# A change to a kernel

A Trainium2 kernel in raw Bass. Each change is traced through the code before it is run; then its result is given, and at the end why.

## The inputs

From the reference program:

~~~python
kernel_name = 'mk_gnn_resnorm_d1_gnn_r32_e8a216'
_drawn_inputs = setup_inputs
def setup_inputs(seed: int=0):
    np.random.seed(seed)
    _w = jnp.asarray
    def _rec_inputs():
        import jax
        import jax.numpy as jnp
        _gk = jax.random.key(seed)
        x = -0.0005121 + 1.001 * jax.random.normal(jax.random.fold_in(_gk, 1), (3125, 64), jnp.float32)
        _s = jax.random.randint(jax.random.fold_in(_gk, 2), (25000,), 0, 3125, jnp.int32)
        _d = jax.random.randint(jax.random.fold_in(_gk, 3), (25000,), 0, 3125, jnp.int32)
        _loop = jnp.arange(3125, dtype=jnp.int32)
        src = jnp.concatenate([_s, _d, _loop])
        dst = jnp.concatenate([_d, _s, _loop])
        _o = jnp.argsort(dst, stable=True)
        src = src[_o]
        dst = dst[_o]
        edge_weight1 = jax.random.uniform(jax.random.fold_in(_gk, 12), (53125, 1), jnp.float32, 0.0, 0.999999)
        return (x, src, dst, edge_weight1)
    x, src, dst, edge_weight1 = _rec_inputs()
    def _L0_gnn_setup():
        import jax, jax.numpy as jnp
        import numpy as np
        N_NODES = 50000
        N_EDGES = 25000
        NODE_NF = 64
        HIDDEN_NF = 128
        def _linear_params(key, fan_in, fan_out):
            kw, kb = jax.random.split(key)
            bound = 1.0 / np.sqrt(fan_in)
            W = jax.random.uniform(kw, (fan_in, fan_out), minval=-bound, maxval=bound, dtype=jnp.float32)
            b = jax.random.uniform(kb, (fan_out,), minval=-bound, maxval=bound, dtype=jnp.float32)
            return (W, b)
        key = jax.random.key(seed)
        ks = jax.random.split(key, 8)
        h = jax.random.normal(ks[0], (N_NODES, NODE_NF), dtype=jnp.float32)
        row = jax.random.randint(ks[1], (N_EDGES,), 0, N_NODES)
        col = jax.random.randint(ks[2], (N_EDGES,), 0, N_NODES)
        dist = jax.random.uniform(ks[3], (N_EDGES, 1), dtype=jnp.float32)
        eW1, eb1 = _linear_params(ks[4], 2 * NODE_NF + 1, HIDDEN_NF)
        eW2, eb2 = _linear_params(ks[5], HIDDEN_NF, HIDDEN_NF)
        nW1, nb1 = _linear_params(ks[6], HIDDEN_NF + NODE_NF, HIDDEN_NF)
        nW2, nb2 = _linear_params(ks[7], HIDDEN_NF, NODE_NF)
        return {'h': h, 'row': row, 'col': col, 'dist': dist, 'eW1': eW1, 'eb1': eb1, 'eW2': eW2, 'eb2': eb2, 'nW1': nW1, 'nb1': nb1, 'nW2': nW2, 'nb2': nb2}
    _L0_gnn_all = _L0_gnn_setup()
    _L0_gnn_in = {k: v for k, v in _L0_gnn_all.items() if k in ('eW1', 'eb1', 'eW2', 'eb2', 'nW1', 'nb1', 'nW2', 'nb2')}
    del _L0_gnn_all
    return {'x': x, 'src': src, 'dst': dst, 'edge_weight1': edge_weight1, 'L0_gnn_eW1': _L0_gnn_in['eW1'], 'L0_gnn_eb1': _L0_gnn_in['eb1'], 'L0_gnn_eW2': _L0_gnn_in['eW2'], 'L0_gnn_eb2': _L0_gnn_in['eb2'], 'L0_gnn_nW1': _L0_gnn_in['nW1'], 'L0_gnn_nb1': _L0_gnn_in['nb1'], 'L0_gnn_nW2': _L0_gnn_in['nW2'], 'L0_gnn_nb2': _L0_gnn_in['nb2']}
def setup_inputs(seed=0):
    import zlib
    import numpy as np
    out = dict(_drawn_inputs(seed))
    spreads = {}
    factors = {'edge_weight1': 39.441, 'L0_gnn_nb1': 4.257}
    for name, (base, spread) in spreads.items():
        noise = np.random.default_rng([zlib.crc32(name.encode()), seed]).standard_normal(out[name].shape)
        drawn = base * np.exp(spread * noise) if base else spread * noise
        out[name] = jnp.asarray(drawn.astype(out[name].dtype))
    for name, factor in factors.items():
        out[name] = (out[name] * factor).astype(out[name].dtype)
    return out
~~~

## The kernel

This version passes the check below. Parts that the changes do not touch are left out, as marked.

~~~python
from contextlib import ExitStack
import concourse.bass as bass
from concourse import mybir
F32 = mybir.dt.float32
BF16 = mybir.dt.bfloat16
I32 = mybir.dt.int32
ALU = mybir.AluOpType
ACT = mybir.ActivationFunctionType
AX = mybir.AxisListType
ENG = mybir.EngineType
NODES, NF, HID = 3125, 64, 128
EDGES = 53125
LO = 125
WIN = NODES // LO
EP = 125
ECOL = EDGES // EP
SLOT = 128
GT = 4
SPLITS = 3
EPS = 1e-5
ROUND = 1.5 * 2.0 ** 23
LOAD = [50, 30, 40, 42, 54, 52, 52, 52, 53]
CHUNKS = len(LOAD)
COL0 = [sum(LOAD[:k]) for k in range(CHUNKS)]
EVEN = [n + n % 2 for n in LOAD]
LEFT = WIN * (SLOT - 1)
def full_tiles(k):
    n = (EP * LOAD[k] + (LEFT if k else 0)) // SLOT
    return n + 1 - n % 2
FULL = [full_tiles(k) for k in range(CHUNKS)]
COLS = [n + WIN for n in FULL]
SURE = [-(-(EP * sum(LOAD[:k + 1]) - LEFT) // SLOT) for k in range(CHUNKS)]
FLUSH = EDGES // SLOT
TILES = FLUSH + WIN
GROUPS = TILES // GT
TABLE = 512
CMAX, NMAX, BATCH = max(COLS), max(EVEN), 6
V = 4
MERGED = 4
HALF = WIN // 2 + 1
WSPLIT = [(0, HALF), (HALF, WIN)]
RING = 6
HOT_RING = 5
SORTS = 3
TURNED = 3
ENC = 8192
TAG = 1 << 29
assert sum(LOAD) == ECOL and TILES % GT == 0 and all(n % 2 == 0 for n in LOAD[:-1]) and V * CMAX <= 512
assert all(EP * COL0[k] // SLOT + FULL[k] <= TABLE for k in range(CHUNKS)) and EP * max(LOAD) + SLOT <= 8000
def chunk_of(g):
    for k in range(CHUNKS):
        if GT * (g + 1) <= SURE[k]:
            return k
    return CHUNKS - 1
def batches(k):
    return [(a, min(BATCH, LOAD[k] - a)) for a in range(0, LOAD[k], BATCH)]
MATCH, SCAN, TOTAL, OFFSET, SUM, SLOTS, DEST, WINDOW, SORT, READ, CARRY, CLOSE, ENCODE, NODES_OF, NODE_X, RESIDUAL, CARRIED = (
    "match", "scan", "total", "offset", "sum", "slots", "dest", "window", "sort", "read", "carry", "close", "encode",
    "nodes_of", "node_x", "residual", "carried")
VECTOR, TENSOR = {}, {}
def at(table, step, *parts):
    table.setdefault(step, []).extend(parts)
def sorts(k, hots, steps):
    for i, (v, t) in enumerate(zip(hots, steps)):
        at(VECTOR, v, (SORT, k, i))
        at(TENSOR, t, (SORT, k, i))
        HOT_STEP.append(v)
    assert len(hots) == len(steps) == len(batches(k))
HOT_STEP = [-1] * len(batches(0))
# ... lines 70 to 131 left out
CODED = {0: (0, COL0[1]), 1: (COL0[1], COL0[2]), 2: (COL0[2], COL0[3]), 3: (COL0[3], ECOL)}
CODED_STEP = {5: 2, 12: 3}
CARRY_AT = {s + 1: k for s, parts in TENSOR.items() for name, k, i in parts if name == CARRY}
SORT_STEP = [-1] * len(batches(0)) + [s for s in sorted(TENSOR) for name, k, i in TENSOR[s] if name == SORT]
SIGNALLED = [n for n, s in enumerate(SORT_STEP) if s < 0 or n + SORTS < len(HOT_STEP) and HOT_STEP[n + SORTS] < s + 2]
BAT0 = [sum(len(batches(j)) for j in range(k)) for k in range(CHUNKS)]
FLUSH_GROUP = FLUSH // GT
TIGHT = FLUSH_GROUP - 4
SPANS = [(max(0, GT * n - FLUSH % GT), GT * n + GT - FLUSH % GT) for n in range(TILES // GT - FLUSH_GROUP)]
assert SPANS[-1][1] == WIN
PAIRS = [(b, min(b + 2, WIN)) for b in range(0, WIN, 2)]
PAIR_SPANS = [(a, min(a + 4, len(PAIRS))) for a in range(0, len(PAIRS), 4)]
PARTS = [(s, b, min(b + 4, WIN)) for s in range(1, SPLITS) for b in range(0, WIN, 4)]
USE_PQ = len(PAIR_SPANS)
USE_PARTS = USE_PQ + len(PAIRS)
USES = USE_PARTS + len(PARTS)
def part_use(s, b1):
    if s == 0:
        return USE_PQ + (b1 + 1) // 2 - 1
    return USE_PARTS + PARTS.index((s, (b1 - 1) // 4 * 4, b1))
OUT_SPANS = [(0, SPANS[1][1])] + SPANS[2:]
OUTS = len(OUT_SPANS)
LAST_SPLIT = [(0, 13), (13, 21), (21, WIN)]
ACT_SQUARES = (1, 3)
SUMMED = (2, 4, 1, 3, 5)
ROWS = [(0, 112), (112, LO)]
def build(nc, x, src, dst, edge_weight, eW1, eb1, eW2, eb2, nW1, nb1, nW2, nb2, out):
    with ExitStack() as ctx:
        def sb(name, shape, dt=F32):
            return ctx.enter_context(nc.sbuf_tensor(name, shape, dt))
        def ps(name, shape, dt=F32):
            return ctx.enter_context(nc.psum_tensor(name, shape, dt))
        def sem(name):
            return ctx.enter_context(nc.semaphore(name))
        q_table = nc.dram_tensor("q_table", [NODES, HID], F32).ap()
# ... lines 167 to 169 left out
        iota_f = sb("iota_f", [128, 512])
# ... lines 171 to 175 left out
        four_p = sb("four_p", [128, 1])
        ident_f = sb("ident_f", [128, 128])
        ident_b = sb("ident_b", [128, 128], BF16)
        minus_b = sb("minus_b", [128, 128], BF16)
        pick_b = sb("pick_b", [SPLITS, SPLITS * SPLITS], BF16)
        before = sb("before", [128, 128])
        ones = sb("ones", [128, 128])
        ones3 = sb("ones3", [SPLITS, 128], BF16)
        w1_sb = sb("w1_sb", [2 * NF, 2, 2, HID])
        eb1_sb = sb("eb1_sb", [HID, 1])
        w2_sb = sb("w2_sb", [HID, HID])
        bw_in = sb("bw_in", [1, 2, HID])
        bw_part = sb("bw_part", [SPLITS, 2, SPLITS, HID], BF16)
        b2_rows = sb("b2_rows", [SPLITS, GT, HID], BF16)
        n1x_sb = sb("n1x_sb", [2 * NF, 2, HID])
        n1a_sb = sb("n1a_sb", [HID, HID])
        nb1_sb = sb("nb1_sb", [HID, 1])
# ... lines 193 to 207 left out
        win_b = sb("win_b", [EP, ECOL + 1], BF16)
# ... lines 209 to 217 left out
        total, run_end, run_prev, rank, carried, summed, rounded, tiles, tiles_upto, base = (
            sb(name, [EP, WIN]) for name in (
                "total", "run_end", "run_prev", "rank", "carried", "summed", "rounded", "tiles", "tiles_upto", "base"))
# ... lines 221 to 258 left out
        turn_ps = ps("turn_ps", [128, 512])
# ... lines 260 to 267 left out
        def bank_of(k):
            return k % 2 if k else 1
        one_ps = [t[0:EP, 511:512] for t in flat_ps]
        pre_ps = [ps(f"pre_ps{i}", [128, 512]) for i in range(2)]
        e_ps = [ps(f"e_ps{i}", [128, 512]) for i in range(2)]
        seg_ps = ps("seg_ps", [128, 512])
        y_banks = [e_ps[1], turn_ps, pre_ps[0], e_ps[0], turn_ps, pre_ps[0]]
        hid_banks = [flat_ps[0], flat_ps[1]] * 3 + [flat_ps[0]]
        work_ps = [pre_ps[0], pre_ps[1], e_ps[0], e_ps[1]]
        names = ("src_in src_rest_in dst_in w_landed x_in w1_in b2_in_sem w2_in nodes_in iotas_ready fills_ready zeros_ready "
                 "v_done ident_ready consts_ready agg_clear work_ready work_read wc_in "
                 "b2_ps_ready b2_copied q_stored enc_ready load_ready "
                 "totals_ready offsets_ready dest_ready dests_ready upto_ready window_ready window_read rest_ready restT_ready "
                 "to_ready hots_ready sort_mm sorted_ready index_ready sort_read w_split w_full w_parted "
                 "hot_ready w_placed hotT_ps_ready hotT_ready hot32_ready step_ready pre_ready h1_ready e_ready e2_ready seg_ready "
                 "agg_added agg_whole hx_ps_ready hx_ready x_centred hid_ps_ready hid_summed hid_ready y_ready y_read ln_var ln_squared ln_squares ln_sd ln_done ln_inverse ln_first out_stored").split()
        (src_in, src_rest_in, dst_in, w_landed, x_in, w1_in, b2_in_sem, w2_in, nodes_in, iotas_ready, fills_ready, zeros_ready,
         v_done, ident_ready, consts_ready, agg_clear, work_ready, work_read, wc_in,
         b2_ps_ready, b2_copied, q_stored, enc_ready, load_ready,
         totals_ready, offsets_ready, dest_ready, dests_ready, upto_ready, window_ready, window_read, rest_ready, restT_ready,
         to_ready, hots_ready, sort_mm, sorted_ready, index_ready, sort_read, w_split, w_full, w_parted,
         hot_ready, w_placed, hotT_ps_ready, hotT_ready, hot32_ready, step_ready, pre_ready, h1_ready, e_ready, e2_ready, seg_ready,
         agg_added, agg_whole, hx_ps_ready, hx_ready, x_centred, hid_ps_ready, hid_summed, hid_ready, y_ready, y_read, ln_var, ln_squared, ln_squares, ln_sd, ln_done, ln_inverse, ln_first, out_stored) = (
            sem(n) for n in names)
        rows_in = [sem(f"rows_in{i}") for i in range(RING)]
        HOTS = [2 if k < MERGED else 1 + V for k in range(CHUNKS) for _ in batches(k)]
        FILLS = 7
        def first_done(m):
            return (step_ready, m + 1) if m <= TIGHT else (pre_ready, m - TIGHT)
        def second_done(m):
            return (step_ready, m + 3) if m < TIGHT - 1 else (e_ready, m - TIGHT + 2)
        def seg_done(m):
            return (step_ready, m + 5) if m < TIGHT - 3 else (seg_ready, m - TIGHT + 4)
        def turn_done(g):
            return (hotT_ps_ready, g + 1) if g < 2 else (step_ready, g - 1) if g - 2 <= TIGHT else (hotT_ps_ready, g - TIGHT)
        def table(t, t0, n, width):
            flat = t[:].rearrange("p t e -> p (t e)")
            at = slice(t0 * width, (t0 + n) * width) if isinstance(t0, int) else bass.ds(t0 * width, n * width)
            return flat[:, at].rearrange("p (t e) -> p t e", e=width)
        def windows_of(t, n):
            b0, b1 = SPANS[n]
            return t[:, 0:(b1 - b0) * LO].rearrange("p (b l) -> p b l", b=b1 - b0)
        block = ctx.enter_context(nc.Block())
        @block.sync
        def _(sp):
            def load_nodes(c0, c1, landed):
                for a, b in ROWS:
                    sp.dma_start(src_i[a:b, c0:c1], src.rearrange("(p t) -> p t", p=EP)[a:b, c0:c1]).then_inc(landed, 16)
            load_nodes(*CODED[0], src_in)
            for a, b in ROWS:
                sp.dma_start(w_in[a:b, :], edge_weight.rearrange("(p t) o -> p (t o)", p=EP)[a:b, :]).then_inc(w_landed, 16)
            for a, b in ROWS:
                sp.dma_start(dst_i[a:b, :], dst.rearrange("(p t) -> p t", p=EP)[a:b, :]).then_inc(dst_in, 16)
            load_nodes(COL0[1], ECOL, src_rest_in)
            sp.dma_start(eb1_sb[:], eb1.rearrange("(f a) -> f a", a=1)).then_inc(w2_in, 16)
            sp.dma_start(bw_in[:, 0, :], eb2.rearrange("(a f) -> a f", a=1)).then_inc(b2_in_sem, 16)
            sp.dma_start(bw_in[:, 1, :], eW1[2 * NF:2 * NF + 1, :]).then_inc(b2_in_sem, 16)
            sp.dma_start(w2_sb[:], eW2).then_inc(w2_in, 16)
            for e in range(2):
                sp.dma_start(n1x_sb[NF * e:NF * e + NF, e, :], nW1[0:NF, :]).then_inc(nodes_in, 16)
            sp.dma_start(n1a_sb[:], nW1[NF:NF + HID, :]).then_inc(nodes_in, 16)
            sp.dma_start(nb1_sb[:], nb1.rearrange("(f a) -> f a", a=1)).then_inc(nodes_in, 16)
            sp.dma_start(n2_sb[:], nW2).then_inc(nodes_in, 16)
            sp.dma_start(nb2_sb[:], nb2.rearrange("(a f) -> a f", a=1).to_broadcast([LO, NF])).then_inc(nodes_in, 16)
            q_rows_out = q_table.rearrange("(p b) f -> p b f", b=WIN)
            for n0, n1 in ((0, 7), (7, len(PAIRS))):
                sp.wait_ge(work_read, USE_PQ + n1)
                b0, b1 = PAIRS[n0][0], PAIRS[n1 - 1][1]
                for a, b in ROWS:
                    sp.dma_start(q_rows_out[a:b, b0:b1, :], q_sb[a:b, b0:b1, :]).then_inc(q_stored, 16)
            sp.wait_ge(b2_copied, SPLITS)
            sp.dma_start(p_table[LO:128].rearrange("p b s f -> p b (s f)"),
                         bw_part[:, 1].rearrange("p s f -> p (s f)").unsqueeze(1).to_broadcast([SPLITS, WIN, SPLITS * HID])) \
                .then_inc(wc_in, 16)
            for i, (b0, b1) in enumerate(LAST_SPLIT):
                sp.wait_ge(*((ln_done, i) if i else (ln_first, 1)))
                for a, b in ROWS:
                    sp.dma_start(out.rearrange("(p b) f -> p b f", b=WIN)[a:b, b0:b1, :],
                                 yc[a:b, b0:b1, :]).then_inc(out_stored, 16)
            sp.wait_ge(out_stored, 32 * len(LAST_SPLIT))
        @block.scalar
        def _(act):
            A = nc.scalar
            for a, b in ROWS:
                act.dma_start(x_sb[a:b, :], x.rearrange("(p b) f -> p (b f)", b=WIN)[a:b, :]).then_inc(x_in, 16)
            for e in range(2):
                act.dma_start(w1_sb[NF * e:NF * e + NF, :, e, :],
                              eW1[0:2 * NF, :].rearrange("(q p) f -> p q f", q=2)).then_inc(w1_in, 16)
            def clear(t):
                A.activation(t[:], ones[:, 0:1].to_broadcast([HID, NODES]), ACT.Copy, scale=0.0).then_inc(agg_clear, 1)
            act.wait_ge(fills_ready, 1)
            clear(agg[0])
            def twice(values):
                return values.unsqueeze(2).to_broadcast([EP, values.shape[1], 2])
            def high(t, a, b):
                return t[:, a:b].bitcast(BF16).rearrange("p (c e) -> p c e", e=2)[:, :, 1]
            def load_twice(v, a, b):
                t = w_in if v == 0 else enc_i[:, v - 1, :]
                A.activation(load[:, a:b, v, :], twice(high(t, a, b)), ACT.Copy).then_inc(load_ready, 1)
            def load_coded(k):
                act.wait_ge(enc_ready, k + 1)
                for v in range(1, V):
                    load_twice(v, *CODED[k])
# ... lines 371 to 389 left out
            def starts(k):
                return nc.values_load_multi_w_load_instructions(
                    queue_i[0:1, k:k + 1], engines=(ENG.Activation,), min_val=0, max_val=EP * COL0[k] // SLOT,
                    skip_runtime_bounds_check_because="no more full tiles than edges / 128")[1][0]
# ... lines 394 to 399 left out
            for q, (b0, b1) in enumerate(PAIRS):
                n = b1 - b0
                act.wait_ge(work_ready, USE_PQ + q + 1)
                both = work_ps[(USE_PQ + q) % 4][0:LO, 0:2 * n * HID].rearrange("p (q b f) -> p q b f", q=2, b=n)
                A.activation(p_table[0:LO, b0:b1, 0, :], both[:, 0], ACT.Copy)
                A.activation(q_sb[:, b0:b1, :], both[:, 1], ACT.Copy).then_inc(work_read, 1)
                if q == 2:
                    act.wait_ge(w_landed, 32)
                    load_twice(0, 0, ECOL)
                if q == 6:
                    load_coded(0)
            def copy_part(i):
                s, b0, b1 = PARTS[i]
                act.wait_ge(work_ready, USE_PARTS + i + 1)
                A.activation(p_table[0:LO, b0:b1, s, :],
                             work_ps[(USE_PARTS + i) % 4][0:LO, 0:(b1 - b0) * HID].rearrange("p (b f) -> p b f", b=b1 - b0),
                             ACT.Copy).then_inc(work_read, 1)
            for s in range(SPLITS):
                if s:
                    copy_part(s - 1)
                act.wait_ge(b2_ps_ready, s + 1)
                A.activation(bw_part[:, :, s, :], seg_ps[0:SPLITS, 0:2 * HID].rearrange("p (a f) -> p a f", a=2),
                             ACT.Copy).then_inc(b2_copied, 1)
            act.wait_ge(b2_ps_ready, SPLITS + 1)
            A.activation(b2_rows[:], seg_ps[0:SPLITS, 2 * HID:3 * HID].unsqueeze(1).to_broadcast([SPLITS, GT, HID]),
                         ACT.Copy).then_inc(b2_copied, 1)
            clear(agg[1])
            for i in range(2, len(PARTS)):
                copy_part(i)
                if i == 4:
                    split_weights(0)
                if i == 9:
                    load_coded(1)
            act.wait_ge(w2_in, 32)
            def place_weights(g):
                act.wait_ge(hot_ready, g + 1)
                if g == 0 or chunk_of(g) != chunk_of(g - 1):
                    act.wait_ge(w_parted, chunk_of(g) + 1)
                A.activation(hot[:, g % HOT_RING, :, LO:128], w_parts[:, GT * g:GT * g + GT, :], ACT.Copy).then_inc(w_placed, 1)
            def convert(g):
                if g >= 4:
                    act.wait_ge(*seg_done(g - 4))
                A.activation(hot32[:, g % 4], hot[:, g % HOT_RING, :, 0:LO], ACT.Copy).then_inc(hot32_ready, 1)
            def turned(g):
                act.wait_ge(*turn_done(g))
                if g >= TURNED:
                    act.wait_ge(*first_done(g - TURNED))
                if g in CARRY_AT:
                    A.activation(restT[:], restT_ps, ACT.Copy).then_inc(restT_ready, 1)
                A.activation(hotT[:, g % TURNED, :], hotT_ps, ACT.Copy).then_inc(hotT_ready, 1)
            def silu1(m):
                act.wait_ge(*first_done(m))
                if m >= 2:
                    act.wait_ge(*second_done(m - 2))
                A.activation(h1[:, m % 2, :], pre_ps[m % 2][:], ACT.Silu, bias=eb1_sb[:, 0:1]).then_inc(h1_ready, 1)
            def silu2(m):
                act.wait_ge(*second_done(m))
                if m >= 2:
                    act.wait_ge(*seg_done(m - 2))
                A.activation(e2[:, m % 2, :], e_ps[m % 2][:], ACT.Silu).then_inc(e2_ready, 1)
            def node_x(n):
                b0, b1 = SPANS[n]
                act.wait_ge(hx_ps_ready, n + 1)
                act.wait_ge(q_stored, 64)
                A.activation(hx[:, b0 * LO:b1 * LO], hid_banks[n][:, 0:(b1 - b0) * LO], ACT.Copy).then_inc(hx_ready, 1)
            def hidden(n):
                b0, b1 = SPANS[n]
                if n == 0:
                    act.wait_ge(nodes_in, 96)
                act.wait_ge(hid_summed, n + 1)
                if n >= 5:
                    act.wait_ge(y_ready, n - 4)
                A.activation(hT[:, n % 4, 0:(b1 - b0) * LO] if n else hT_first[:], hid_sb[:, n % 2, 0:(b1 - b0) * LO], ACT.Silu,
                             bias=nb1_sb[:, 0:1]).then_inc(hid_ready, 1)
            def first_squares():
                act.wait_ge(y_read, 1)
                for b in range(*OUT_SPANS[0]):
                    act.wait_ge(ln_var, b)
                    A.activation(square[:], yc[:, b, :], ACT.Square, accum_out=stat[:, 1, b:b + 1]).then_inc(ln_var, 1)
            def squares(i):
                b0, b1 = OUT_SPANS[i]
                act.wait_ge(y_read, i + 1)
                A.activation(squared[:, 1 + ACT_SQUARES.index(i), 0:b1 - b0, :], yc[:, b0:b1, :], ACT.Square).then_inc(ln_squared, 1)
            def deviation(i):
                b0, b1 = LAST_SPLIT[i]
                act.wait_ge(ln_var, OUT_SPANS[0][1])
                act.wait_ge(ln_squares, max(SUMMED.index(j) for j in SUMMED if OUT_SPANS[j][1] <= b1) + 1)
                A.activation(stat[:, 2, b0:b1], stat[:, 1, b0:b1], ACT.Sqrt, bias=eps_sb[:, 0:1],
                             scale=1.0 / NF).then_inc(ln_sd, 1)
            place_weights(0)
            turned(0)
            place_weights(1)
            turned(1)
            place_weights(2)
            for m in range(GROUPS):
# ... lines 495 to 509 left out
                if TIGHT < m < GROUPS - 3:
                    place_weights(m + 3)
                convert(m)
                if m in CODED_STEP:
                    load_coded(CODED_STEP[m])
                for name, n, i in TENSOR.get(m, ()):
                    if name == NODE_X:
# ... lines 517 to 527 left out
            hidden(6)
            act.wait_ge(fills_ready, FILLS)
            A.activation(root[:], eps_sb[:], ACT.Sqrt)
            squares(3)
# ... lines 532 to 535 left out
        def _(pool):
            P = nc.gpsimd
            P.iota(part_i[:], pattern=[[0, 1]], base=0, channel_multiplier=1).then_inc(iotas_ready, 1)
            P.iota(iota_i[:], pattern=[[1, 512]], base=0, channel_multiplier=0).then_inc(iotas_ready, 1)
            P.iota(dest_i[:], pattern=[[128, V], [1, WIN]], base=0, channel_multiplier=0).then_inc(iotas_ready, 1)
            fills = [(ones[:], 1.0), (ones3[:], 1.0), (run_prev[:], 0.0), (carried[:], 0.0), (win_b[:, ECOL:ECOL + 1], -1.0),
                     (queue_f[:], 0.0), (eps_sb[:], EPS)]
            zeros = [(w1_sb[NF:2 * NF, :, 0, :], 0.0), (w1_sb[0:NF, :, 1, :], 0.0), (xT[NF:2 * NF, len(PAIRS) - 1, :], 0.0),
                     (n1x_sb[NF:2 * NF, 0, :], 0.0), (n1x_sb[0:NF, 1, :], 0.0)]
            P.memset(fills[0][0], 1.0).then_inc(fills_ready, 1)
            pool.wait_ge(fills_ready, 1)
            for n, (t, value) in enumerate(zeros):
                pool.wait_ge(zeros_ready, n)
                P.memset(t, value).then_inc(zeros_ready, 1)
            pool.wait_ge(zeros_ready, len(zeros))
            for n, (t, value) in enumerate(fills):
                if n:
                    pool.wait_ge(fills_ready, n)
                    P.memset(t, value).then_inc(fills_ready, 1)
            pool.wait_ge(q_stored, 64)
            for g in range(GROUPS):
                if g == 0 or chunk_of(g) != chunk_of(g - 1):
# ... lines 558 to 570 left out
        def _(pe):
            def mm(o, lhsT, rhs, start, stop, **kw):
                return nc.tensor.matmul(o, lhsT, rhs, start=start, stop=stop, **kw)
            def sort(k, i):
                c, n = COLS[k], BAT0[k] + i
                a, m = batches(k)[i]
                if i == 0 and k:
                    pe.wait_ge(window_read, k + 1)
                pe.wait_ge(hots_ready, sum(HOTS[:n + 1]))
                for b in range(m):
                    last = mm(sort_ps[k % 2][:, :, 0:c], row_hot[:, n % SORTS, b, :], load_hot[:, n % SORTS, b, :, 0:c],
                              a + b == 0, k == 0 and a + b == LOAD[k] - 1)
                if n in SIGNALLED:
                    last.then_inc(sort_mm, 1)
# ... lines 585 to 627 left out
            def p_part(i):
                s, b0, b1 = PARTS[i]
                u = USE_PARTS + i
                o = work_ps[u % 4][0:LO, 0:(b1 - b0) * HID]
                pe.wait_ge(work_read, max(u - 4, part_use(s - 1, b1)) + 1)
                for b in range(b0, b1, 2):
                    n = min(2, b1 - b)
                    mm(o[:, (b - b0) * HID:(b - b0 + n) * HID], xT[0:n * NF, b // 2, :],
                       w1_sb[0:n * NF, 0, 0:n, :].rearrange("p b f -> p (b f)"), b == b0, False)
                for t in range(s):
                    last = mm(o, minus_b[0:LO, 0:LO], p_table[0:LO, b0:b1, t, :], False, t == s - 1)
                last.then_inc(work_ready, 1)
            parts = iter(range(len(PARTS)))
            def p_parts(n):
                for _ in range(n):
                    p_part(next(parts))
            pe.wait_ge(b2_in_sem, 32)
            for s in range(SPLITS):
                if s:
                    p_parts(1)
                    pe.wait_ge(b2_copied, s)
                last = mm(seg_ps[0:SPLITS, 0:2 * HID], ones[0:1, 0:SPLITS], bw_in[:].rearrange("p a f -> p (a f)"), True, s == 0)
                for t in range(s):
                    last = mm(seg_ps[0:SPLITS, 0:2 * HID], minus_b[0:SPLITS, 0:SPLITS], bw_part[:, :, t, :], False, t == s - 1)
                last.then_inc(b2_ps_ready, 1)
            sort(0, 0)
            pe.wait_ge(b2_copied, SPLITS)
            for s in range(SPLITS):
                last = mm(seg_ps[0:SPLITS, 2 * HID:3 * HID], pick_b[:, SPLITS * s:SPLITS * (s + 1)], bw_part[:, 0, s, :],
                          s == 0, s == SPLITS - 1)
            last.then_inc(b2_ps_ready, 1)
            for i in range(1, len(batches(0))):
                sort(0, i)
                if i in (1, 3, 5):
                    p_parts(1)
            def turn(g):
                pe.wait_ge(w_placed, g + 1)
                if g >= 1:
                    pe.wait_ge(hotT_ready, g)
                for j in range(GT):
                    last = nc.tensor.transpose(hotT_ps[:, j * 128:(j + 1) * 128], hot[:, g % HOT_RING, j, :], ident_b[:])
                if g in CARRY_AT:
                    pe.wait_ge(rest_ready, CARRY_AT[g])
                    last = nc.tensor.transpose(restT_ps, rest[:].rearrange("p v b -> p (v b)"), ident_b[:])
                return last
            p_flat = p_table[:].rearrange("p b s f -> p (b s f)")
            def first_layer(m):
# ... lines 675 to 679 left out
                pe.wait_ge(rows_in[m % RING], 16 * GT * (m // RING + 1))
                pe.wait_ge(hotT_ready, m + 1)
                if m >= 2:
                    pe.wait_ge(h1_ready, m - 1)
# ... lines 684 to 689 left out
                return last
            def second_layer(m):
                pe.wait_ge(h1_ready, m + 1)
                if m >= 2:
                    pe.wait_ge(e2_ready, m - 1)
                mm(e_ps[m % 2][:], ones3[:], b2_rows[:].rearrange("p j f -> p (j f)"), True, False)
                for j in range(GT):
                    last = mm(e_ps[m % 2][:, j * HID:(j + 1) * HID], h1[:, m % 2, j * 128:(j + 1) * 128], w2_sb[:],
                              False, j == GT - 1)
                return last
            def segment(m):
                pe.wait_ge(e2_ready, m + 1)
                pe.wait_ge(hot32_ready, m + 1)
                if m >= 1:
                    pe.wait_ge(agg_added, m * GT)
                for j in range(GT):
                    last = mm(seg_ps[:, j * LO:(j + 1) * LO], e2[:, m % 2, j * HID:(j + 1) * HID],
                              hot32[:, m % 4, j, :], True, True)
                return last
            def x_part(n):
                b0, b1 = SPANS[n]
                out = windows_of(hid_banks[n], n)
                firsts = [b0 + (b0 + e) % 2 for e in range(2) if b0 + (b0 + e) % 2 < b1]
                for first in firsts:
                    q0, q1 = first // 2, (b1 - 1 - first) // 2 + first // 2 + 1
                    last = mm(out[:, first - b0:b1 - b0:2, :], n1x_sb[:, first % 2, :], xT[:, q0:q1, :],
                              first == firsts[0], first == firsts[-1])
                return last
            def node_x(n):
                pe.wait_ge(w_parted, CHUNKS)
                pe.wait_ge(nodes_in, 96)
                pe.wait_ge(zeros_ready, 5)
                if n >= 2:
                    pe.wait_ge(hx_ready, n - 1)
                x_part(n).then_inc(hx_ps_ready, 1)
            def hidden(n):
                b0, b1 = SPANS[n]
                if n < 2:
                    pe.wait_ge(hx_ready, len(SPANS))
                else:
                    pe.wait_ge(hid_summed, n - 1)
                pe.wait_ge(agg_whole, n + 1)
                pe.wait_ge(agg_added, GT * (FLUSH_GROUP + n + 1))
                mm(hid_banks[n][:, 0:(b1 - b0) * LO], n1a_sb[:], agg[0][:, b0 * LO:b1 * LO], True, True) \
                    .then_inc(hid_ps_ready, 1)
            def node_out(i):
                b0, b1 = OUT_SPANS[i]
                n = i + 1
                pe.wait_ge(hid_ready, n + 1)
                if i == 0:
                    pe.wait_ge(x_centred, 1)
                if i >= 4:
                    pe.wait_ge(y_read, i - 2)
                for b in range(b0, b1):
                    at = b - SPANS[n][0]
# ... lines 745 to 757 left out
            p_parts(3)
            pe.wait_ge(work_read, USES)
            pe.wait_ge(wc_in, 16)
            pe.wait_ge(b2_copied, SPLITS + 1)
            pe.wait_ge(w2_in, 32)
            turn(0).then_inc(hotT_ps_ready, 1)
            turn(1).then_inc(hotT_ps_ready, 1)
            for m in range(GROUPS):
                first = first_layer(m)
# ... lines 767 to 785 left out
                    second_layer(m).then_inc(e_ready, 1)
                if m >= TIGHT:
                    segment(m - 1).then_inc(seg_ready, 1)
                if m == GROUPS - 1:
                    pe.wait_ge(y_read, 1)
                if m > TIGHT:
                    second_layer(m).then_inc(e_ready, 1)
                n = m - FLUSH_GROUP - 2
# ... lines 794 to 797 left out
                if m == GROUPS - 2:
                    node_out(0)
            segment(GROUPS - 1).then_inc(seg_ready, 1)
            hidden(5)
            node_out(1)
# ... lines 803 to 806 left out
        def _(dve):
            D = nc.vector
            steps = [0]
            def mark(ins):
                steps[0] += 1
                ins.then_inc(v_done, 1)
                return steps[0]
            def done(step):
                dve.wait_ge(v_done, step)
            def then(ins):
                done(mark(ins))
            dve.wait_ge(iotas_ready, 3)
            mark(D.tensor_copy(part_f[:], part_i[:]))
            then(D.tensor_copy(iota_f[:], iota_i[:]))
            D.tensor_scalar(ident_f[:], iota_f[:, 0:128], part_f[:, 0:1], None, ALU.is_equal).then_inc(ident_ready, 1)
            mark(D.tensor_scalar(before[:], iota_f[:, 0:128], part_f[:, 0:1], None, ALU.is_gt))
            mark(D.tensor_copy(iota0_b[:], iota_f[:, 0:128]))
# ... lines 824 to 826 left out
            mark(D.tensor_scalar(four_p[:], part_f[:], 4.0, None, ALU.mult))
            dve.wait_ge(ident_ready, 1)
            mark(D.tensor_copy(ident_b[:], ident_f[:]))
            then(D.tensor_scalar(minus_b[:], ident_f[:], -1.0, None, ALU.mult))
            D.tensor_scalar(pick_b[:], iota_f[0:SPLITS, 0:SPLITS * SPLITS], four_p[0:SPLITS, 0:1], None,
                            ALU.is_equal).then_inc(consts_ready, 1)
            def nodes(a, b):
                then(D.tensor_copy(node_f[:, a:b], src_i[:, a:b]))
                then(D.tensor_scalar(lo_t[:, a:b], node_f[:, a:b], 1.0 / WIN, -(WIN // 2) / WIN, ALU.mult, ALU.add))
                then(D.tensor_scalar(lo_f[:, a:b], lo_t[:, a:b], ROUND, -ROUND, ALU.add, ALU.add))
                then(D.scalar_tensor_tensor(win_b[:, a:b], lo_f[:, a:b], -float(WIN), node_f[:, a:b], ALU.mult, ALU.add))
            def encode(a, b):
                bits = w_in[:, a:b].bitcast(I32)
                mark(D.tensor_scalar(enc_t[:, 0, a:b], bits, 15, 16, ALU.bitwise_and, ALU.logical_shift_left))
                mark(D.tensor_scalar(enc_t[:, 1, a:b], lo_f[:, a:b], float(1 << 20), float(TAG + (1 << 20)), ALU.mult, ALU.add))
                then(D.tensor_scalar(enc_i[:, 1, a:b], bits, 12, 0x0FFF0000, ALU.logical_shift_left, ALU.bitwise_and))
                mark(D.tensor_scalar(enc_i[:, 0, a:b], dst_i[:, a:b], 16, TAG, ALU.logical_shift_left, ALU.bitwise_or))
                mark(D.tensor_scalar(enc_i[:, 1, a:b], enc_i[:, 1, a:b], TAG, None, ALU.bitwise_or))
                D.tensor_tensor(enc_i[:, 2, a:b], enc_t[:, 0, a:b], enc_t[:, 1, a:b], ALU.bitwise_or).then_inc(enc_ready, 1)
            added, picked, scanned = {}, {}, {}
            def part(name, k, i):
# ... lines 848 to 975 left out
            def queue(k):
                if k and k not in starts:
                    starts[k] = nc.values_load_multi_w_load_instructions(
                        queue_i[0:1, k:k + 1], engines=(ENG.DVE,), min_val=0, max_val=EP * COL0[k] // SLOT,
                        skip_runtime_bounds_check_because="no more full tiles than edges / 128")[1][0]
                return starts.get(k, 0)
            def pairs(ap):
                return ap.rearrange("p v (a b) -> p v a b", b=2)
            def sort(k, i):
                c, n = COLS[k], BAT0[k] + i
                a, m = batches(k)[i]
                q, c0 = n % SORTS, COL0[k] + a
                if n >= SORTS:
                    if n - SORTS in SIGNALLED:
                        dve.wait_ge(sort_mm, SIGNALLED.index(n - SORTS) + 1)
                    else:
                        dve.wait_ge(step_ready, SORT_STEP[n - SORTS] + 2)
                if i == 0:
                    dve.wait_ge(load_ready, 1 + (V - 1) * (min(k, 3) + 1))
                def iota(width):
                    return iota0_b[0:EP, 0:width].rearrange("p (a b) -> p a b", b=2).unsqueeze(1) \
                        .to_broadcast([EP, m, width // 2, 2])
                def each(t, width):
                    return t.unsqueeze(2).to_broadcast([EP, m, width // 2, 2])
                made = mark(D.tensor_tensor(pairs(col_hot[:, q, 0:m, 0:c]), iota(c), each(col2[:, a:a + m, :], c), ALU.is_equal))
                D.tensor_tensor(pairs(row_hot[:, q, 0:m, :]), iota(SLOT), each(row2[:, a:a + m, :], SLOT),
                                ALU.is_equal).then_inc(hots_ready, 1)
                done(made)
                if k < MERGED:
                    wide = [EP, m, V, c // 2, 2]
                    D.tensor_tensor(load_hot[:, q, 0:m, :, 0:c].rearrange("p m v (a b) -> p m v a b", b=2),
                                    pairs(col_hot[:, q, 0:m, 0:c]).unsqueeze(2).to_broadcast(wide),
                                    load[:, c0:c0 + m, :, :].unsqueeze(3).to_broadcast(wide), ALU.mult).then_inc(hots_ready, 1)
                    return
                for v in range(V):
                    D.tensor_tensor(pairs(load_hot[:, q, 0:m, v, 0:c]), pairs(col_hot[:, q, 0:m, 0:c]),
                                    each(load[:, c0:c0 + m, v, :], c), ALU.mult).then_inc(hots_ready, 1)
# ... lines 1013 to 1053 left out
            def one_hots(g):
                if g >= HOT_RING:
                    dve.wait_ge(*turn_done(g - HOT_RING))
                    dve.wait_ge(hot32_ready, g - HOT_RING + 1)
                D.tensor_tensor(pairs(hot[:, g % HOT_RING]),
                                iota1_b[:].rearrange("p (a b) -> p a b", b=2).unsqueeze(1).to_broadcast([128, GT, 64, 2]),
                                lo2[:, GT * g:GT * g + GT, :].unsqueeze(2).to_broadcast([128, GT, 64, 2]),
                                ALU.is_equal).then_inc(hot_ready, 1)
# ... lines 1062 to 1078 left out
            def merge(n):
                b0, b1 = SPANS[n]
                dve.wait_ge(agg_added, GT * (FLUSH_GROUP + 1))
                o = agg[0][:, b0 * LO:b1 * LO]
                D.tensor_tensor(o, o, agg[1][:, b0 * LO:b1 * LO], ALU.add).then_inc(agg_whole, 1)
            def add_x(n):
                b0, b1 = SPANS[n]
                if n < 2:
                    dve.wait_ge(hx_ready, len(SPANS))
                else:
                    dve.wait_ge(hid_ready, n - 1)
                dve.wait_ge(hid_ps_ready, n + 1)
                D.tensor_tensor(hid_sb[:, n % 2, 0:(b1 - b0) * LO], hid_banks[n][:, 0:(b1 - b0) * LO], hx[:, b0 * LO:b1 * LO],
                                ALU.add).then_inc(hid_summed, 1)
            def add_out(i):
                b0, b1 = OUT_SPANS[i]
                w = b1 - b0
                if i == 0:
                    dve.wait_ge(x_centred, 1)
                dve.wait_ge(y_ready, i + 1)
                D.tensor_tensor(yc[:, b0:b1, :], yc[:, b0:b1, :],
                                y_banks[i][0:LO, 0:w * NF].rearrange("p (b f) -> p b f", b=w), ALU.add).then_inc(y_read, 1)
            def squares(i):
                b0, b1 = OUT_SPANS[i]
                dve.wait_ge(y_read, i + 1)
                then(D.tensor_tensor(squared[:, 0, 0:b1 - b0, :], yc[:, b0:b1, :], yc[:, b0:b1, :], ALU.mult))
            def sum_squares(i):
                b0, b1 = OUT_SPANS[i]
                if i in ACT_SQUARES:
                    dve.wait_ge(ln_squared, ACT_SQUARES.index(i) + 1)
                at = squared[:, 1 + ACT_SQUARES.index(i) if i in ACT_SQUARES else 0, 0:b1 - b0, :]
                D.tensor_reduce(stat[:, 1, b0:b1], at, AX.X, ALU.add).then_inc(ln_squares, 1)
                dve.wait_ge(ln_squares, SUMMED.index(i) + 1)
            def inverse(i):
                b0, b1 = LAST_SPLIT[i]
                dve.wait_ge(ln_sd, i + 1)
                D.reciprocal(stat[:, 0, b0:b1], stat[:, 2, b0:b1]).then_inc(ln_inverse, 1)
            def scale(i):
                b0, b1 = LAST_SPLIT[i]
                dve.wait_ge(ln_inverse, i + 1)
                D.tensor_tensor(yc[:, b0:b1, :], yc[:, b0:b1, :],
                                stat[:, 0, b0:b1].unsqueeze(2).to_broadcast([LO, b1 - b0, NF]), ALU.mult).then_inc(ln_done, 1)
# ... lines 1121 to 1189 left out
_INS = ["x", "src", "dst", "edge_weight1", "L0_gnn_eW1", "L0_gnn_eb1", "L0_gnn_eW2", "L0_gnn_eb2",
        "L0_gnn_nW1", "L0_gnn_nb1", "L0_gnn_nW2", "L0_gnn_nb2"]
def kernel(**inputs):
# ... lines 1193 to 1198 left out
    for name in _INS:
        a = _np.ascontiguousarray(inputs[name])
        arrays[f"in_{name}_dram"] = a
        args.append(nc.dram_tensor(f"in_{name}_dram", a.shape, _mybir.dt.from_np(a.dtype), kind="ExternalInput").ap())
    args.append(nc.dram_tensor("out_0_dram", (NODES, NF), _mybir.dt.float32, kind="ExternalOutput").ap())
# ... lines 1204 to 1207 left out
~~~

## The check

Each version is built for the chip and then run in the instruction-level simulator with its race detector on. The run must end, and the outputs must be finite and agree with the reference within bounds. A version can fail by a data race, a semaphore race, a deadlock, NaN or inf, wrong values, a read of memory that it has not written, or a refusal by the build. The simulator fills memory that was never written with NaN and refuses most reads of bytes that still belong to an earlier tile.

## Change 1, to the kernel above

~~~diff
--- before.py
+++ after.py
@@ -177,16 +177,14 @@
         ident_f = sb("ident_f", [128, 128])
         ident_b = sb("ident_b", [128, 128], BF16)
         minus_b = sb("minus_b", [128, 128], BF16)
-        pick_b = sb("pick_b", [SPLITS, SPLITS * SPLITS], BF16)
         before = sb("before", [128, 128])
         ones = sb("ones", [128, 128])
-        ones3 = sb("ones3", [SPLITS, 128], BF16)
         w1_sb = sb("w1_sb", [2 * NF, 2, 2, HID])
         eb1_sb = sb("eb1_sb", [HID, 1])
         w2_sb = sb("w2_sb", [HID, HID])
-        bw_in = sb("bw_in", [1, 2, HID])
-        bw_part = sb("bw_part", [SPLITS, 2, SPLITS, HID], BF16)
-        b2_rows = sb("b2_rows", [SPLITS, GT, HID], BF16)
+        wc_row = sb("wc_row", [1, HID])
+        wc_part = sb("wc_part", [SPLITS, SPLITS, HID], BF16)
+        b2_sb = sb("b2_sb", [128, HID])
         n1x_sb = sb("n1x_sb", [2 * NF, 2, HID])
         n1a_sb = sb("n1a_sb", [HID, HID])
         nb1_sb = sb("nb1_sb", [HID, 1])
@@ -271,19 +269,19 @@
         pre_ps = [ps(f"pre_ps{i}", [128, 512]) for i in range(2)]
         e_ps = [ps(f"e_ps{i}", [128, 512]) for i in range(2)]
         seg_ps = ps("seg_ps", [128, 512])
-        y_banks = [e_ps[1], turn_ps, pre_ps[0], e_ps[0], turn_ps, pre_ps[0]]
+        y_banks = [turn_ps, e_ps[1], pre_ps[0], e_ps[0], turn_ps, pre_ps[0]]
         hid_banks = [flat_ps[0], flat_ps[1]] * 3 + [flat_ps[0]]
         work_ps = [pre_ps[0], pre_ps[1], e_ps[0], e_ps[1]]
-        names = ("src_in src_rest_in dst_in w_landed x_in w1_in b2_in_sem w2_in nodes_in iotas_ready fills_ready zeros_ready "
-                 "v_done ident_ready consts_ready agg_clear work_ready work_read wc_in "
-                 "b2_ps_ready b2_copied q_stored enc_ready load_ready "
+        names = ("src_in src_rest_in dst_in w_landed x_in w1_in wc_row_in w2_in nodes_in iotas_ready fills_ready zeros_ready "
+                 "v_done ident_ready consts_ready e_set b2_in bias_ready agg_clear work_ready work_read wc_in "
+                 "wc_ps_ready wc_copied q_stored enc_ready load_ready "
                  "totals_ready offsets_ready dest_ready dests_ready upto_ready window_ready window_read rest_ready restT_ready "
                  "to_ready hots_ready sort_mm sorted_ready index_ready sort_read w_split w_full w_parted "
                  "hot_ready w_placed hotT_ps_ready hotT_ready hot32_ready step_ready pre_ready h1_ready e_ready e2_ready seg_ready "
                  "agg_added agg_whole hx_ps_ready hx_ready x_centred hid_ps_ready hid_summed hid_ready y_ready y_read ln_var ln_squared ln_squares ln_sd ln_done ln_inverse ln_first out_stored").split()
-        (src_in, src_rest_in, dst_in, w_landed, x_in, w1_in, b2_in_sem, w2_in, nodes_in, iotas_ready, fills_ready, zeros_ready,
-         v_done, ident_ready, consts_ready, agg_clear, work_ready, work_read, wc_in,
-         b2_ps_ready, b2_copied, q_stored, enc_ready, load_ready,
+        (src_in, src_rest_in, dst_in, w_landed, x_in, w1_in, wc_row_in, w2_in, nodes_in, iotas_ready, fills_ready, zeros_ready,
+         v_done, ident_ready, consts_ready, e_set, b2_in, bias_ready, agg_clear, work_ready, work_read, wc_in,
+         wc_ps_ready, wc_copied, q_stored, enc_ready, load_ready,
          totals_ready, offsets_ready, dest_ready, dests_ready, upto_ready, window_ready, window_read, rest_ready, restT_ready,
          to_ready, hots_ready, sort_mm, sorted_ready, index_ready, sort_read, w_split, w_full, w_parted,
          hot_ready, w_placed, hotT_ps_ready, hotT_ready, hot32_ready, step_ready, pre_ready, h1_ready, e_ready, e2_ready, seg_ready,
@@ -291,7 +289,7 @@
             sem(n) for n in names)
         rows_in = [sem(f"rows_in{i}") for i in range(RING)]
         HOTS = [2 if k < MERGED else 1 + V for k in range(CHUNKS) for _ in batches(k)]
-        FILLS = 7
+        FILLS = 6
         def first_done(m):
             return (step_ready, m + 1) if m <= TIGHT else (pre_ready, m - TIGHT)
         def second_done(m):
@@ -320,9 +318,9 @@
                 sp.dma_start(dst_i[a:b, :], dst.rearrange("(p t) -> p t", p=EP)[a:b, :]).then_inc(dst_in, 16)
             load_nodes(COL0[1], ECOL, src_rest_in)
             sp.dma_start(eb1_sb[:], eb1.rearrange("(f a) -> f a", a=1)).then_inc(w2_in, 16)
-            sp.dma_start(bw_in[:, 0, :], eb2.rearrange("(a f) -> a f", a=1)).then_inc(b2_in_sem, 16)
-            sp.dma_start(bw_in[:, 1, :], eW1[2 * NF:2 * NF + 1, :]).then_inc(b2_in_sem, 16)
+            sp.dma_start(wc_row[:], eW1[2 * NF:2 * NF + 1, :]).then_inc(wc_row_in, 16)
             sp.dma_start(w2_sb[:], eW2).then_inc(w2_in, 16)
+            sp.dma_start(b2_sb[:], eb2.rearrange("(a f) -> a f", a=1).to_broadcast([128, HID])).then_inc(b2_in, 16)
             for e in range(2):
                 sp.dma_start(n1x_sb[NF * e:NF * e + NF, e, :], nW1[0:NF, :]).then_inc(nodes_in, 16)
             sp.dma_start(n1a_sb[:], nW1[NF:NF + HID, :]).then_inc(nodes_in, 16)
@@ -335,9 +333,9 @@
                 b0, b1 = PAIRS[n0][0], PAIRS[n1 - 1][1]
                 for a, b in ROWS:
                     sp.dma_start(q_rows_out[a:b, b0:b1, :], q_sb[a:b, b0:b1, :]).then_inc(q_stored, 16)
-            sp.wait_ge(b2_copied, SPLITS)
+            sp.wait_ge(wc_copied, SPLITS)
             sp.dma_start(p_table[LO:128].rearrange("p b s f -> p b (s f)"),
-                         bw_part[:, 1].rearrange("p s f -> p (s f)").unsqueeze(1).to_broadcast([SPLITS, WIN, SPLITS * HID])) \
+                         wc_part[:].rearrange("p s f -> p (s f)").unsqueeze(1).to_broadcast([SPLITS, WIN, SPLITS * HID])) \
                 .then_inc(wc_in, 16)
             for i, (b0, b1) in enumerate(LAST_SPLIT):
                 sp.wait_ge(*((ln_done, i) if i else (ln_first, 1)))
@@ -417,12 +415,8 @@
             for s in range(SPLITS):
                 if s:
                     copy_part(s - 1)
-                act.wait_ge(b2_ps_ready, s + 1)
-                A.activation(bw_part[:, :, s, :], seg_ps[0:SPLITS, 0:2 * HID].rearrange("p (a f) -> p a f", a=2),
-                             ACT.Copy).then_inc(b2_copied, 1)
-            act.wait_ge(b2_ps_ready, SPLITS + 1)
-            A.activation(b2_rows[:], seg_ps[0:SPLITS, 2 * HID:3 * HID].unsqueeze(1).to_broadcast([SPLITS, GT, HID]),
-                         ACT.Copy).then_inc(b2_copied, 1)
+                act.wait_ge(wc_ps_ready, s + 1)
+                A.activation(wc_part[:, s, :], seg_ps[0:SPLITS, 0:HID], ACT.Copy).then_inc(wc_copied, 1)
             clear(agg[1])
             for i in range(2, len(PARTS)):
                 copy_part(i)
@@ -486,6 +480,13 @@
                 act.wait_ge(ln_squares, max(SUMMED.index(j) for j in SUMMED if OUT_SPANS[j][1] <= b1) + 1)
                 A.activation(stat[:, 2, b0:b1], stat[:, 1, b0:b1], ACT.Sqrt, bias=eps_sb[:, 0:1],
                              scale=1.0 / NF).then_inc(ln_sd, 1)
+            def put_bias(m):
+                A.activation(e_ps[m % 2][:].rearrange("p (j f) -> p j f", j=GT), b2_sb[:].unsqueeze(1).to_broadcast([128, GT, HID]),
+                             ACT.Copy).then_inc(bias_ready, 1)
+            act.wait_ge(b2_in, 16)
+            act.wait_ge(e_set, 1)
+            put_bias(0)
+            put_bias(1)
             place_weights(0)
             turned(0)
             place_weights(1)
@@ -510,6 +511,12 @@
                 if TIGHT < m < GROUPS - 3:
                     place_weights(m + 3)
                 convert(m)
+                if 2 <= m <= TIGHT:
+                    act.wait_ge(e2_ready, m - 1)
+                    put_bias(m - 2)
+                if m == TIGHT or TIGHT < m < GROUPS - 1:
+                    act.wait_ge(e2_ready, m)
+                    put_bias(m - 1)
                 if m in CODED_STEP:
                     load_coded(CODED_STEP[m])
                 for name, n, i in TENSOR.get(m, ()):
@@ -538,7 +545,7 @@
             P.iota(part_i[:], pattern=[[0, 1]], base=0, channel_multiplier=1).then_inc(iotas_ready, 1)
             P.iota(iota_i[:], pattern=[[1, 512]], base=0, channel_multiplier=0).then_inc(iotas_ready, 1)
             P.iota(dest_i[:], pattern=[[128, V], [1, WIN]], base=0, channel_multiplier=0).then_inc(iotas_ready, 1)
-            fills = [(ones[:], 1.0), (ones3[:], 1.0), (run_prev[:], 0.0), (carried[:], 0.0), (win_b[:, ECOL:ECOL + 1], -1.0),
+            fills = [(ones[:], 1.0), (run_prev[:], 0.0), (carried[:], 0.0), (win_b[:, ECOL:ECOL + 1], -1.0),
                      (queue_f[:], 0.0), (eps_sb[:], EPS)]
             zeros = [(w1_sb[NF:2 * NF, :, 0, :], 0.0), (w1_sb[0:NF, :, 1, :], 0.0), (xT[NF:2 * NF, len(PAIRS) - 1, :], 0.0),
                      (n1x_sb[NF:2 * NF, 0, :], 0.0), (n1x_sb[0:NF, 1, :], 0.0)]
@@ -641,21 +648,16 @@
             def p_parts(n):
                 for _ in range(n):
                     p_part(next(parts))
-            pe.wait_ge(b2_in_sem, 32)
+            pe.wait_ge(wc_row_in, 16)
             for s in range(SPLITS):
                 if s:
                     p_parts(1)
-                    pe.wait_ge(b2_copied, s)
-                last = mm(seg_ps[0:SPLITS, 0:2 * HID], ones[0:1, 0:SPLITS], bw_in[:].rearrange("p a f -> p (a f)"), True, s == 0)
+                    pe.wait_ge(wc_copied, s)
+                last = mm(seg_ps[0:SPLITS, 0:HID], ones[0:1, 0:SPLITS], wc_row[:], True, s == 0)
                 for t in range(s):
-                    last = mm(seg_ps[0:SPLITS, 0:2 * HID], minus_b[0:SPLITS, 0:SPLITS], bw_part[:, :, t, :], False, t == s - 1)
-                last.then_inc(b2_ps_ready, 1)
+                    last = mm(seg_ps[0:SPLITS, 0:HID], minus_b[0:SPLITS, 0:SPLITS], wc_part[:, t, :], False, t == s - 1)
+                last.then_inc(wc_ps_ready, 1)
             sort(0, 0)
-            pe.wait_ge(b2_copied, SPLITS)
-            for s in range(SPLITS):
-                last = mm(seg_ps[0:SPLITS, 2 * HID:3 * HID], pick_b[:, SPLITS * s:SPLITS * (s + 1)], bw_part[:, 0, s, :],
-                          s == 0, s == SPLITS - 1)
-            last.then_inc(b2_ps_ready, 1)
             for i in range(1, len(batches(0))):
                 sort(0, i)
                 if i in (1, 3, 5):
@@ -690,12 +692,10 @@
                 return last
             def second_layer(m):
                 pe.wait_ge(h1_ready, m + 1)
-                if m >= 2:
-                    pe.wait_ge(e2_ready, m - 1)
-                mm(e_ps[m % 2][:], ones3[:], b2_rows[:].rearrange("p j f -> p (j f)"), True, False)
+                pe.wait_ge(bias_ready, m + 1)
                 for j in range(GT):
                     last = mm(e_ps[m % 2][:, j * HID:(j + 1) * HID], h1[:, m % 2, j * 128:(j + 1) * 128], w2_sb[:],
-                              False, j == GT - 1)
+                              False, True, skip_group_check=True)
                 return last
             def segment(m):
                 pe.wait_ge(e2_ready, m + 1)
@@ -738,6 +738,7 @@
                 pe.wait_ge(hid_ready, n + 1)
                 if i == 0:
                     pe.wait_ge(x_centred, 1)
+                    pe.wait_ge(hotT_ready, GROUPS)
                 if i >= 4:
                     pe.wait_ge(y_read, i - 2)
                 for b in range(b0, b1):
@@ -758,8 +759,10 @@
             p_parts(3)
             pe.wait_ge(work_read, USES)
             pe.wait_ge(wc_in, 16)
-            pe.wait_ge(b2_copied, SPLITS + 1)
             pe.wait_ge(w2_in, 32)
+            for t in e_ps:
+                last = mm(t[:], ident_b[:], ident_b[:].unsqueeze(1).to_broadcast([128, GT, 128]), True, True)
+            last.then_inc(e_set, 1)
             turn(0).then_inc(hotT_ps_ready, 1)
             turn(1).then_inc(hotT_ps_ready, 1)
             for m in range(GROUPS):
@@ -786,8 +789,6 @@
                     second_layer(m).then_inc(e_ready, 1)
                 if m >= TIGHT:
                     segment(m - 1).then_inc(seg_ready, 1)
-                if m == GROUPS - 1:
-                    pe.wait_ge(y_read, 1)
                 if m > TIGHT:
                     second_layer(m).then_inc(e_ready, 1)
                 n = m - FLUSH_GROUP - 2
@@ -827,9 +828,8 @@
             mark(D.tensor_scalar(four_p[:], part_f[:], 4.0, None, ALU.mult))
             dve.wait_ge(ident_ready, 1)
             mark(D.tensor_copy(ident_b[:], ident_f[:]))
-            then(D.tensor_scalar(minus_b[:], ident_f[:], -1.0, None, ALU.mult))
-            D.tensor_scalar(pick_b[:], iota_f[0:SPLITS, 0:SPLITS * SPLITS], four_p[0:SPLITS, 0:1], None,
-                            ALU.is_equal).then_inc(consts_ready, 1)
+            done(steps[0])
+            D.tensor_scalar(minus_b[:], ident_f[:], -1.0, None, ALU.mult).then_inc(consts_ready, 1)
             def nodes(a, b):
                 then(D.tensor_copy(node_f[:, a:b], src_i[:, a:b]))
                 then(D.tensor_scalar(lo_t[:, a:b], node_f[:, a:b], 1.0 / WIN, -(WIN // 2) / WIN, ALU.mult, ALU.add))
~~~

### Trace

1. Hunks in order.
- Buffers: `pick_b`, `ones3`, `bw_in`, `bw_part`, `b2_rows` go. `wc_row` [1,128], `wc_part` [3,3,128] bf16 and `b2_sb` [128,128] fp32 come.
- `y_banks` swaps entries 0 and 1: output 0 in `turn_ps`, output 1 in `e_ps[1]`.
- Semaphores: `wc_row_in`, `wc_ps_ready`, `wc_copied` are the renamed ones. `e_set`, `b2_in`, `bias_ready` are new. `FILLS` is 6.
- Sync queue: loads `wc_row`, broadcasts `eb2` to `b2_sb`, and feeds `p_table[LO:128]` from `wc_part`.
- ScalarE: copies only the `wc` splits, gains `put_bias`, two calls before the loop and up to two inside.
- GpSimd: one fill less.
- TensorE: `wc` split loop over 128 columns; the `pick_b` matmuls go; `second_layer` waits `bias_ready` and starts no group; `node_out(0)` waits `hotT_ready`; `e_set` matmuls are added; the `b2_copied` and `y_read` waits go.
- VectorE: `consts_ready` moves onto `minus_b`.

2. Constants. `FLUSH = 53125 // 128 = 415`, `TILES = 440`, `GROUPS = 110`, `FLUSH_GROUP = 103`, `TIGHT = 99`. SBUF use falls per partition (about 3.8 KiB removed against 1.8 KiB added), so space is not in doubt.

3. Does `wc_part` hold data before it is read? `wc_row` lands by one DMA of 16; TensorE waits `wc_row_in` 16. The matmul has lhsT `ones[0:1, 0:3]`, rhs [1,128], output `seg_ps[0:3, 0:128]`. For s=0 it is start and stop; ScalarE waits `wc_ps_ready` 1, writes `wc_part[:, 0, :]`, raises `wc_copied` to 1. For s=1 TensorE waits `wc_copied` 1, restarts the bank, and subtracts split 0. For s=2 it waits 2. The sync queue waits 3 before the DMA to `p_table`. Every read has its writer.

4. `seg_ps` is next written by `segment(0)`. The removed wait `b2_copied, SPLITS + 1` guarded it. TensorE still waits `wc_in` 16, and that DMA is issued only after `wc_copied` 3, so the last ScalarE read of `seg_ps` is ordered by that chain.

5. `minus_b` and `ident_b`. Before, `consts_ready` followed both through `then`. Now `done(steps[0])` waits until the marked `ident_b` copy has finished, and `minus_b` itself raises `consts_ready`. A waiter on `consts_ready` therefore still has both. TensorE's wait on it lies in left-out lines, and the old waiter had the same meaning. VectorE's `steps` count is formed at build, so the missing mark shifts nothing.

6. Fills: the list now has six entries, n runs 1 to 5, and the count ends at 6, which `FILLS` matches. Removing the second entry moves later ones earlier, so an unseen lower literal would cover more, not less. A literal 7 cannot be seen anywhere.

7. Accumulation onto a ScalarE write: will `start=False` add or overwrite? The Trainium skill's PSUM page says ScalarE writes leave `has_written` alone, and that a matmul without the start flag adds to engine-written data where the bit is set. It warns that a non-zero seed is unsafe where an earlier start left the bit clear. So the bits must be set on all 512 columns and 128 partitions of both banks.

8. The added `for t in e_ps:` matmul has K=128, M=128 and a moving operand [128,4,128], 512 columns, start True. It clears the bank's bits and then sets them on every column it writes, which is the whole bank. It follows `work_read, USES`, so the `p_part` uses of `e_ps` are over and read. The operand is bf16 with a stride-0 middle dimension, a legal access pattern of a read.

9. Does any later start flag clear those bits? `second_layer` now uses `False, True` only. The old `y_banks[0] = e_ps[1]` would have done so at m=108, with `second_layer(109)` still ahead in that bank. Output 0 is now in `turn_ps`. Output 1 comes after `segment(GROUPS - 1)`, past all second layers; output 3, in `e_ps[0]`, is later still. The bits stay set.

10. Count `bias_ready`. Two calls before the loop give 2. At m=2, `put_bias(0)` fills bank 0 for group 2: count 3. At m=50, `put_bias(48)` fills bank 0 for group 50: 51. At m=99 the first branch gives 100 (group 99, bank 1), the second `put_bias(98)` gives 101 (group 100, bank 0). At m=108 `put_bias(107)` gives 110 (group 109, bank 1). `second_layer(m)` asks for m+1, hence at most 110. Parities match throughout.

11. Can `put_bias` overwrite sums not yet read? At m=50 it waits `e2_ready` 49, so `silu2(48)` has read bank 0. At m=108 it waits 108, so `silu2(107)` has read bank 1. The removed `e2_ready, m - 1` wait in `second_layer` is implied, since the bias it waits for was written after that same level.

12. Deadlock in the steady part? `second_done(m)` gives `step_ready` m+3, so group m-2's second layer is in step m. ScalarE's bias for group m is put in trip m and needed in step m+2. The `e2_ready, m - 1` wait needs `silu2(m-2)` already on the queue, whose input is ready at `step_ready` m+1, the level `convert(m)` also needs. The exact place of `silu2` is left out.

13. Deadlock at the turn, m=99? `second_layer(99)` needs bias 100, put after `e2_ready` 98, that is `silu2(97)`, ready at `step_ready` 100. That step mark cannot depend on `second_layer(99)`, since `h1_ready` 100 itself needs it. The second put waits `e2_ready` 99, `silu2(98)`, fed by `second_layer(98)` with bias 99 from trip 98. `segment(98)` in step 99 wants the same level. For m=100, `second_layer(100)` finds bias 101 from trip 99. No cycle appears in the printed lines.

14. Startup: ScalarE waits `b2_in` 16 and `e_set` 1 before `place_weights(0)`. TensorE's `e_set` matmuls precede `turn(0)`, which waits `w_placed` 1. All their waits (`work_read`, `wc_in`, `w2_in`) depend on earlier ScalarE and DMA work. The signal on the second matmul covers the first, as TensorE matmuls complete in program order.

15. `turn_ps` for output 0: `turn(109)` writes it, `turned(109)` reads it. `node_out(0)` waits `hotT_ready` 110, past that last read. Could this wait hang at m=108? `place_weights(109)` is issued in trip 106, and `turned(109)` waits `first_done(106)`, already issued. ScalarE's only `y_ready` waits are in `hidden(5)` and later. The wait is met.

16. Reuse of the output banks: `turn_ps` is used by outputs 0 and 4; i=4 waits `y_read` 2, covering the read of output 0. `e_ps[1]` for output 1 follows `segment(109)`, which waited `e2_ready` 110, so `silu2(109)` has read it. The removed `y_read, 1` wait protected only the old `e_ps[1]` reuse before `second_layer(109)`.

17. Legality of `put_bias`: ScalarE writes fp32 PSUM, one bank, [128,4,128], reading `b2_sb` broadcast. The 4-byte write is allowed. The bias varies along the free dimension and matches the old fp32 sums. `skip_group_check=True` goes through the existing `**kw`; the Trainium skill does not say how the builder treats it.

18. Weighing: no fault is found. The riskiest access is the matmul adding onto ScalarE's bias; it is closed by the whole-bank `e_set` matmul and by moving output 0 off `e_ps[1]`. What remains open is the unseen order of `silu2` around trip 99. The forecast is that the version passes.

Verdict before the run: it passes the check (chance of passing: 83 in 100).

### Result

The version passed the check. It also gave the right result on a Trainium2 chip.

## Why change 1 passed

A near version failed with a data race:

~~~text
PsumBankConflict: PSUM bank conflict (core 0): PE WRITE(e_ps1) and the earlier Activation WRITE(e_ps1) both use PSUM bank 6, partitions 0-31, and nothing orders them: the earlier instruction is Activation instruction #777 and engine PE is only synchronized with Activation instructions through #775.
Prior Instruction I-2094 : ACT Activation wait:S[e2_ready]>=108 out=[dt.float32@e_ps1_set:[[512, 128], [1, 512]]] in=[dt.float32@b2_sb_set:[[128, 128], [0, 4], [1, 128]], 0, 1, 0] func=ActivationFunctionType.Copy  update:S[bias_ready]++1
[cut]
~~~

From that version to this one:

~~~diff
--- before.py
+++ after.py
@@ -270,5 +270,5 @@
         e_ps = [ps(f"e_ps{i}", [128, 512]) for i in range(2)]
         seg_ps = ps("seg_ps", [128, 512])
-        y_banks = [e_ps[1], turn_ps, pre_ps[0], e_ps[0], turn_ps, pre_ps[0]]
+        y_banks = [turn_ps, e_ps[1], pre_ps[0], e_ps[0], turn_ps, pre_ps[0]]
         hid_banks = [flat_ps[0], flat_ps[1]] * 3 + [flat_ps[0]]
         work_ps = [pre_ps[0], pre_ps[1], e_ps[0], e_ps[1]]
@@ -739,4 +739,5 @@
                 if i == 0:
                     pe.wait_ge(x_centred, 1)
+                    pe.wait_ge(hotT_ready, GROUPS)
                 if i >= 4:
                     pe.wait_ge(y_read, i - 2)
@@ -789,6 +790,4 @@
                 if m >= TIGHT:
                     segment(m - 1).then_inc(seg_ready, 1)
-                if m == GROUPS - 1:
-                    pe.wait_ge(y_read, 1)
                 if m > TIGHT:
                     second_layer(m).then_inc(e_ready, 1)
~~~

It holds because output 0 no longer shares a bank with the pre-loaded biases. In trip 108 ScalarE runs `put_bias(107)`: wait `e2_ready` 108, write `e_ps[1]`, raise `bias_ready` to 110. TensorE asks for 110 only in `second_layer(109)`. `node_out(0)` runs under `if m == GROUPS - 2`, when TensorE's last bias wait is 109.

The near version kept `y_banks[0] = e_ps[1]`. Its message shows the ScalarE write with `S[e2_ready]>=108` into `e_ps1`, and a PE write that nothing orders after it. That PE write is very likely `node_out(0)`; the message prints no PE operands. The rule, in the message and on the PSUM page, is that two engines on one bank and quadrant need an order. The removed `y_read` wait came too late to supply it.

The starting kernel had no `put_bias`. There `segment(107)` had waited `e2_ready` 108 before `node_out(0)`, and `y_read` 1 held `second_layer(109)` back.

Now output 0 uses `turn_ps`, guarded by `hotT_ready, GROUPS`. Output 1 takes `e_ps[1]` after `segment(109)`, which waits `e2_ready` 110. The added sums keep the bias because `e_set` set both banks' bits and `second_layer` never starts a group.

The trace in hindsight. Steps 9, 15 and 16 decided it: bank swap, `hotT_ready` wait, late use of `e_ps[1]`. Step 9 framed the old bank as a bit-clearing danger; the near run shows an unordered write pair there, which no step named.

Step 6 is false in "A literal 7 cannot be seen anywhere": `((0, 7), (7, len(PAIRS)))` prints one, though for pairs, not fills.

The counts 3, 51, 100, 101 and 110 recount correctly. Steps 5, 12, 13 and 15 rested partly on left-out lines: the `consts_ready` waiter, the places of `silu2` and `turned`, and `hotT_ps` lying in `turn_ps`. The pass settles in the simulator the deadlock doubt at trip 99 and the builder's handling of `skip_group_check`; the right chip result settles the accumulation onto ScalarE's bias there.

To carry over. When ScalarE begins to pre-write a PSUM bank for a later matmul, check every other TensorE writer of that bank between the pre-write and the wait that matches it, and move it, or order it before the pre-write together with a whole-bank matmul that sets the bits again, as `e_set`'s does.
